# A change to a kernel

A Trainium2 kernel in raw Bass. Each change is traced through the code before it is run; then its result is given, and at the end why.

## The inputs

The reference program's inputs, by name, type and shape:

~~~text
L0_attn_x: float32 [2, 4096, 256]
L0_attn_Wq: float32 [256, 256]
L0_attn_Wk: float32 [256, 256]
L0_attn_Wv: float32 [256, 256]
L0_attn_Walpha: float32 [256, 16]
L0_attn_Wbeta: float32 [256, 16]
L0_attn_A_log: float32 [16]
L0_attn_dt_bias: float32 [16]
L0_attn_Wgate: float32 [256, 256]
L0_attn_Wout: float32 [256, 256]
L0_attn_rms_w: float32 [16]
L0_ffn_gate_w: float32 [32, 256]
L0_ffn_gate_b: float32 [32]
L0_ffn_w1: float32 [32, 257, 1024]
L0_ffn_w2: float32 [32, 1025, 256]
L0_c: float32 [2, 256]
L0_wmod: float32 [256, 1536]
L1_attn_q_w: float32 [256, 256]
L1_attn_q_b: float32 [256]
L1_attn_k_w: float32 [256, 256]
L1_attn_k_b: float32 [256]
L1_attn_v_w: float32 [256, 256]
L1_attn_v_b: float32 [256]
L1_attn_pk_w: float32 [256, 256]
L1_attn_pk_b: float32 [256]
L1_attn_pv_w: float32 [256, 256]
L1_attn_pv_b: float32 [256]
L1_ffn_gate_w: float32 [12, 256]
L1_ffn_expert_bias: float32 [12]
L1_ffn_w1: float32 [8, 512, 256]
L1_ffn_w2: float32 [8, 256, 512]
L1_c: float32 [2, 256]
L1_wmod: float32 [256, 1536]
~~~

## The kernel

This version passes the check below. Parts that the changes do not touch are left out, as marked.

~~~python
import concourse.bass as bass
from concourse import mybir
from concourse.alu_op_type import AluOpType as ALU
from contextlib import ExitStack
F32 = mybir.dt.float32
ACT = mybir.ActivationFunctionType
AX = mybir.AxisListType
AP = bass.AP
BATCH, SEQ, DIM = 2, 4096, 256
TOKENS = BATCH * SEQ
P = 128
HALVES = DIM // P
HEADS, HEAD = 16, 16
CHUNK = 16
# ... lines 15 to 17 left out
MODS = 6 * DIM
MOD_SA, MOD_CA, MOD_GA, MOD_SB, MOD_CB, MOD_GB = range(6)
START = 1
def at(signals):
    return signals + START
# ... lines 23 to 41 left out
class Chain:
    def __init__(self, engine, sem, start=0):
        self.engine, self.sem, self.start, self.steps = engine, sem, start, 0
        self.last = (sem, start)
    def wait(self):
        self.engine.wait_ge(self.last[0], at(self.last[1]))
    def done(self, instruction):
        self.steps += 1
        self.last = (self.sem, self.start + self.steps)
        return instruction.then_inc(self.sem, 1)
    def tell(self, instruction, sem, value):
        self.last = (sem, value)
        return instruction.then_inc(sem, 1)
def spread(ap, size):
    return ap.unsqueeze(len(ap.shape)).broadcast_to(list(ap.shape) + [size])
# ... lines 57 to 62 left out
def build_modulation(nc, d):
    with ExitStack() as ctx:
        sb = lambda name, shape: ctx.enter_context(nc.sbuf_tensor(name, shape, F32))
        sem = Semaphores(nc, ctx, "")
# ... lines 67 to 69 left out
        rows = sb("mod_rows", [BATCH, 2, MODS])
        tmp = sb("mod_tmp", [BATCH, 2, 2, DIM])
        out_ps = ctx.enter_context(nc.psum_tensor("mod_ps", [BATCH, 2, 4 * 512], F32))
# ... lines 73 to 75 left out
        with nc.Block() as block:
            @block.sync
            def _(sync):
# ... lines 79 to 82 left out
                for l in range(2):
                    for b in range(BATCH):
                        for g in range(GROUPS_PER_BATCH):
                            sync.dma_start(d["mod"][l, b * GROUPS_PER_BATCH + g:b * GROUPS_PER_BATCH + g + 1, :],
                                           rows[b:b + 1, l, :]).then_inc(stored, 16)
                all_steps = d["mod_steps"].shape[0]
                for step in range(all_steps):
                    b = step * BATCH // all_steps
                    sync.dma_start(d["mod_steps"][step:step + 1, :], rows[b:b + 1, 1, :]).then_inc(stored, 16)
                sync.wait_ge(stored, at(16 * (2 * GROUPS + all_steps)))
            @block.scalar
            def _(act):
# ... lines 95 to 97 left out
                for l in range(2):
                    ins = act.copy(rows[:, l, :], out_ps[:, l, 0:MODS])
                    ins.then_inc(copied, 1)
# ... lines 101 to 110 left out
            def _(vec):
# ... lines 112 to 117 left out
                for m in (MOD_GA, MOD_GB):
# ... lines 119 to 125 left out
                    ins = vec.tensor_tensor(part[:, :, m, :], tmp[:, 0], tmp[:, 1], ALU.mult)
                    if m == MOD_GB:
                        seq.tell(ins, gated, 1)
                    else:
                        seq.done(ins)
def layernorm_moments(vec, seq, x, stats, moments, scale_shift, tiles, variances_ready, variances_value):
# ... lines 132 to 145 left out
    seq.tell(vec.scalar_tensor_tensor(var, total, 1.0 / DIM, gap, ALU.mult, ALU.add), variances_ready, variances_value)
def layernorm_scale(vec, seq, x, moments, scale_shift, tiles, rooted, rooted_value, out=None):
# ... lines 148 to 151 left out
    for j in range(tiles):
        seq.done(vec.tensor_scalar(out[:, j, :], x[:, j, :], moments[:, 0, j:j + 1], scale_shift[:, 0, j:j + 1],
                                   ALU.subtract, ALU.mult))
def layernorm_steps(vec, seq, x, stats, moments, scale_shift, tiles, rooted, rooted_value, variances_ready, variances_value, out=None):
    layernorm_moments(vec, seq, x, stats, moments, scale_shift, tiles, variances_ready, variances_value)
    layernorm_scale(vec, seq, x, moments, scale_shift, tiles, rooted, rooted_value, out)
PROJ = 4 * DIM + 2 * HEADS
AB = 2 * HEADS
TILE_CHUNKS = P // CHUNK
TILES_OF_GROUP = CHUNK
TILES = TOKENS // P
PAIRS = CHUNK * CHUNK * HEADS
# ... lines 164 to 170 stand in the diff
    return dram[tile * P:(tile + 1) * P, :]
def build_delta_chunks(nc, d, gamma_last):
    T = CHUNK
    LN = 4
    LAST_A = TILES + 3
    B_AT, C_LAG = TILES_OF_GROUP + 4, TILES_OF_GROUP + 20
    GAMMA_AT = 6
    ITERATIONS = TILES + C_LAG + 1
    PAIR_ROW = 2 * PAIRS // T
    V, K, Q = 0, DIM, 2 * DIM
    with ExitStack() as ctx:
        sb = lambda name, shape: ctx.enter_context(nc.sbuf_tensor("dc_" + name, shape, F32))
        ps = lambda name, shape: ctx.enter_context(nc.psum_tensor("dc_" + name, shape, F32))
        sem = Semaphores(nc, ctx, "dc_")
        both = range(2)
        weights = sb("weights", [P, HALVES, PROJ])
        ident = sb("ident", [P, P])
# ... lines 188 to 194 left out
        scale = sb("scale", [P, 2, LN])
        hT = [sb(f"hT{i}", [P, HALVES, P]) for i in both]
        rows = [sb(f"rows{i}", [P, 4 * DIM]) for i in range(3)]
# ... lines 198 to 212 left out
        Z, AZ, EZ, SQ, W2, ACC, DT, ALPHA, BETA, GAMMA = range(10)
        last = sb("last", [P, HEADS, HEAD])
# ... lines 215 to 217 left out
        blocks = [sb(f"blocks{i}", [P, HEADS, 2, T]) for i in both]
# ... lines 219 to 225 left out
        consts, cleared, rate_ready = map(sem, ("consts", "cleared", "rate_ready"))
        x_in = [sem(f"x_in{i}") for i in both]
        order, order_b, var_ready, rooted, h_ready, turned, hT_ready = map(sem, ("order", "order_b", "var_ready", "rooted", "h_ready", "turned", "hT_ready"))
        vk_done, vk_copied, ab_done, ab_copied, qg_done, rows_ready = map(sem, ("vk_done", "vk_copied", "ab_done", "ab_copied", "qg_done", "rows_ready"))
        squared, small_ready, t2_done, qkT_ready, paired, half_ready, selected = map(sem, (
# ... lines 231 to 234 left out
        b_in, b_small_in, norms_rooted, beta_ready, z_ready, z_abs, z_exp, dt_ready, alpha_ready = map(sem, (
            "b_in", "b_small_in", "norms_rooted", "beta_ready", "z_ready", "z_abs", "z_exp", "dt_ready", "alpha_ready"))
        last_ready, last_turned, last_copied, fac_ready, solved, qkd_ready = map(sem, (
            "last_ready", "last_turned", "last_copied", "fac_ready", "solved", "qkd_ready"))
        fac_out, inverse_out, qkd_out = map(sem.from_zero, ("fac_out", "inverse_out", "qkd_out"))
        c_in = [sem(f"c_in{i}") for i in range(3)]
        blocks_ready, sides_ready, scaled, tile_solved, vw_copied = map(sem, ("blocks_ready", "sides_ready", "scaled", "tile_solved", "vw_copied"))
        out_done = [sem.from_zero(f"out_done{i}") for i in both]
        CONSTS = 16 * (5 + 4 * BATCH)
# ... lines 244 to 247 left out
        with nc.Block() as block:
            @block.sync
            def _(sync):
                def load_x(q):
                    if q >= 2:
                        sync.wait_ge(turned, at((q - 1) * LN))
# ... lines 254 to 267 left out
                def load_tile(c):
# ... lines 269 to 277 left out
                    sync.dma_start(c_rows[i][:, :], tile_rows(d["rows"], c)[:, 0:3 * DIM]).then_inc(c_in[i], 16)
                load_x(0)
                sync.dma_start(weights[:, :, :], d["w_proj"].rearrange("(k p) n -> p k n", p=P)).then_inc(consts, 16)
                sync.dma_start(ident[:, :], d["ident"]).then_inc(consts, 16)
# ... lines 282 to 301 left out
            def _(pool):
                def store_tile(n):
                    pool.wait_ge(rows_ready, at(n + 1))
                    pool.dma_start(tile_rows(d["rows"], n), rows[n % 3][:, :]).then_inc(rows_out[n % 3], 16)
# ... lines 306 to 313 left out
                for n in range(ITERATIONS):
# ... lines 315 to 322 left out
                    if m == TILES_OF_GROUP - 2:
                        pool.wait_ge(solved, at(g + 1))
# ... lines 325 to 337 left out
            def _(pe):
                pe.wait_ge(consts, at(CONSTS))
                def turn(n):
# ... lines 341 to 348 left out
                    mm.then_inc(turned, 1)
# ... lines 350 to 385 left out
                def turn_last(g, solves):
                    pe.wait_ge(last_ready, at(g + 1))
# ... lines 388 to 427 left out
            def _(act):
                act.wait_ge(consts, at(CONSTS))
                act.activation(rate[:, 1, :], rate[:, 0, :], ACT.Exp).then_inc(rate_ready, 1)
                def root(q):
                    act.wait_ge(var_ready, at(q + 1))
                    act.activation(scale[:, 1, :], scale[:, 0, :], ACT.Sqrt).then_inc(rooted, 1)
                def copy_turned(n):
                    act.wait_ge(turned, at(n + 1))
# ... lines 436 to 439 left out
                    for k in range(HALVES):
                        ins = act.activation(hT[n % 2][:, k, :], t1_ps[:, k * P:(k + 1) * P], ACT.Identity, bias=mod_T[:, b, 0, k:k + 1], scale=mod_T[:, b, 1, k:k + 1])
                    ins.then_inc(hT_ready, 1)
                def copy_vk(n):
# ... lines 444 to 448 left out
                    act.copy(rows[n % 3][:, 0:2 * DIM], rows_ps[:, :]).then_inc(vk_copied, 1)
                def copy_ab(n):
# ... lines 451 to 453 left out
                    act.copy(small_row[n % 2][:, 0:AB], t1_ps[:, 2 * P:2 * P + AB]).then_inc(ab_copied, 1)
                def copy_qkT(n):
# ... lines 456 to 459 left out
                    for par in range(2):
                        ins = act.activation(kz[n % 2][:, par, :, :].rearrange("p k t -> p (k t)"), t2_ps[:, 2 * P:4 * P], ACT.Copy, scale=parity[:, par:par + 1])
                    ins.then_inc(qkT_ready, 1)
                def copy_qg(n):
                    act.wait_ge(qg_done, at(n + 1))
                    act.copy(rows[n % 3][:, 2 * DIM:4 * DIM], rows_ps[:, :]).then_inc(rows_ready, 1)
                def square(n):
# ... lines 467 to 469 left out
                    act.activation(squares[n % 2][:, :], rows[n % 3][:, K:K + 2 * DIM], ACT.Square).then_inc(squared, 1)
                def take_first_half(m):
# ... lines 472 to 474 left out
                    act.activation(first_half[:, :].rearrange("p (n t) -> p n t", t=T), pair_ps[:, :, :].rearrange("p r (n c t) -> p (r n) c t", c=2, t=T)[:, :, 0, :],
                                   ACT.Copy, scale=parity[:, 0:1]).then_inc(half_ready, 1)
                def row(n):
                    return steps[:, n, :]
                def make_blocks(c):
# ... lines 480 to 482 left out
                    for par in range(2):
                        ins = act.activation(blocks[c % 2][:, :, par, :], inverse[c % 3][:, :, :], ACT.Copy, scale=parity[:, par:par + 1])
                    ins.then_inc(blocks_ready, 1)
                def copy_vw(c):
# ... lines 487 to 489 left out
                    act.copy(out[c % 2][:, 0:2 * DIM], solve_ps[:, :]).then_inc(vw_copied, 1)
                root(0)
                copy_turned(0)
                for n in range(ITERATIONS):
# ... lines 494 to 513 left out
                    if m == 1:
# ... lines 515 to 517 left out
                        act.activation(row(EZ), row(AZ), ACT.Exp, scale=-1.0).then_inc(z_exp, 1)
                    if m == 3:
                        act.wait_ge(dt_ready, at(g + 1))
                        act.activation(row(ALPHA), row(DT), ACT.Exp, scale=-1.0).then_inc(alpha_ready, 1)
                    if m == GAMMA_AT:
                        act.wait_ge(last_turned, at(g + 1))
                        act.copy(gamma_last[:, :, g * P:(g + 1) * P], solve_ps[:, 0:2 * P].rearrange("p (k c) -> p k c", k=HALVES)).then_inc(last_copied, 1)
# ... lines 525 to 529 left out
            def _(vec):
                vec.memset(decay[:, :], 0.0).then_inc(cleared, 1)
                vec.wait_ge(cleared, at(1))
                vec.memset(view(decay[:, :], [DIM + 1, T], [T, HEADS]), 1.0).then_inc(cleared, 1)
                vec.wait_ge(cleared, at(2))
                vec.wait_ge(consts, at(CONSTS))
# ... lines 536 to 546 left out
                def sum_squares(n):
# ... lines 548 to 550 left out
                    vec.tensor_reduce(small_row[n % 2][:, AB:2 * AB], squares[n % 2][:, :].rearrange("p (h e) -> p h e", e=HEAD), AX.X, ALU.add).then_inc(small_ready, 1)
                def select(m):
# ... lines 553 to 555 left out
                    for r in range(4):
# ... lines 557 to 559 left out
                        ins = vec.scalar_tensor_tensor(to, second, parity[:, 1:2], first, ALU.mult, ALU.add)
                    ins.then_inc(selected, 1)
                def heads(ap):
# ... lines 563 to 573 left out
                def sm(n):
                    return steps[:, n, :].rearrange("p (t h) -> p t h", t=T)
# ... lines 576 to 585 left out
                def invert_norms(g):
# ... lines 587 to 591 left out
                    seq_b.done(vec.tensor_scalar(roots[:, :, HEADS:AB], roots[:, :, HEADS:AB], HEAD ** -0.5, None, ALU.mult))
                def soft_plus(g):
                    vec.wait_ge(z_exp, at(g + 1))
                    seq_b.wait()
                    seq_b.done(vec.tensor_scalar(sm(SQ), sm(EZ), 2.0, None, ALU.add))
                    seq_b.wait()
                    seq_b.done(vec.reciprocal(sm(SQ), sm(SQ)))
                    seq_b.wait()
                    seq_b.done(vec.tensor_tensor(sm(SQ), sm(EZ), sm(SQ), ALU.mult))
                    seq_b.wait()
                    seq_b.done(vec.tensor_tensor(sm(W2), sm(SQ), sm(SQ), ALU.mult))
                    seq_b.wait()
                    seq_b.done(vec.tensor_scalar(sm(ACC), sm(W2), 1.0 / 15.0, None, ALU.mult))
                    for n in (13, 11, 9, 7, 5, 3):
                        seq_b.wait()
                        seq_b.done(vec.scalar_tensor_tensor(sm(ACC), sm(ACC), 1.0 / n, sm(W2), ALU.add, ALU.mult))
                    seq_b.wait()
                    seq_b.done(vec.scalar_tensor_tensor(sm(ACC), sm(ACC), 1.0, sm(SQ), ALU.add, ALU.mult))
                    seq_b.wait()
                    seq_b.done(vec.tensor_scalar(sm(Z), sm(Z), 0.0, None, ALU.max))
                    seq_b.wait()
                    seq_b.done(vec.scalar_tensor_tensor(sm(DT), sm(ACC), 2.0, sm(Z), ALU.mult, ALU.add))
                    seq_b.wait()
                    seq_b.tell(vec.tensor_tensor(sm(DT), sm(DT), rate[:, 1:2, :].broadcast_to([P, T, HEADS]), ALU.mult), dt_ready, g + 1)
                def decays(g):
                    vec.wait_ge(alpha_ready, at(g + 1))
                    if g > 0:
                        seq_b.wait()
                        seq_b.done(vec.memset(view(decay[:, :], [DIM + 1, T], [T, HEADS]), 1.0))
                    for lag in range(1, T):
                        seq_b.wait()
                        seq_b.done(vec.tensor_tensor(lag_v(decay, lag), view(decay[:, :], [DIM + 1, T - lag], [T, HEADS], offset=lag - 1),
                                                     sm(ALPHA)[:, lag:T, :], ALU.mult))
                    seq_b.wait()
                    seq_b.done(vec.tensor_tensor(sm(GAMMA), view(decay[:, :], [1, T], [T, HEADS]),
                                                 sm(ALPHA)[:, 0:1, :].broadcast_to([P, T, HEADS]), ALU.mult))
# ... lines 628 to 634 stand in the diff
                    vec.wait_ge(beta_ready, at(g + 1))
                    if g > 0:
                        vec.wait_ge(fac_out, 16 * g)
                    seq_b.wait()
                    seq_b.done(vec.tensor_tensor(rows_of_pairs(decay), rows_of_pairs(decay), spread(r_k, T), ALU.mult))
                    seq_b.done(vec.tensor_tensor(sm(SQ), sm(BETA), r_k, ALU.mult))
                    seq_b.done(vec.tensor_copy(f[0], sm(BETA)))
                    seq_b.done(vec.scalar_tensor_tensor(f[3], sm(GAMMA), -1.0, r_q, ALU.mult, ALU.mult))
                    seq_b.done(vec.tensor_copy(turned_view(1), r_q))
                    seq_b.wait()
                    seq_b.done(vec.tensor_scalar(turned_view(0), sm(SQ), -1.0, None, ALU.mult))
                    seq_b.done(vec.tensor_tensor(f[1], sm(SQ), sm(GAMMA), ALU.mult))
# ... lines 647 to 657 left out
                def eliminate(g, r):
# ... lines 659 to 665 left out
                    ins = vec.tensor_tensor(rest, rest, product, ALU.add)
                    if r == T - 2:
                        seq_b.tell(ins, solved, g + 1)
                    else:
                        seq_b.done(ins)
                def weigh_queries(g, step):
# ... lines 672 to 674 left out
                    else:
                        seq_b.wait()
                        seq_b.tell(vec.tensor_tensor(rows_of_pairs(qkd), rows_of_pairs(qkd), over_rows(1), ALU.mult), qkd_ready, g + 1)
# ... lines 678 to 701 left out
                        select((n - 4) // 2)
                    if 0 <= n - 1 < TILES:
                        sum_squares(n - 1)
                    if n % LN == 2 and n // LN + 1 < TILES // LN:
                        normalize(n // LN + 1)
                    c = n - C_LAG
                    if 0 <= c < TILES:
                        scale_tile(c)
                    g, m = group_at(n)
                    if m is not None:
                        work_on_group(g, m)
                vec.wait_ge(scaled, at(TILES))
# ... lines 714 to 733 stand in the diff
        consts, cleared = map(sem, ("consts", "cleared"))
# ... lines 735 to 741 stand in the diff
        state_ready = [sem(f"state_ready{b}") for b in range(BATCH)]
        primed = sem("primed")
        decay_ready = [sem(f"decay_ready{b}") for b in range(BATCH)]
# ... lines 745 to 771 stand in the diff
                            sync.dma_start(k_rows[i][rows_of(u), b, :, :],
                                           vw_c[b, bass.ds(tile, 1), :, :, 2 * DIM + unit_column(u):2 * DIM + unit_column(u) + WIDTH].rearrange("a t c f -> (a t) c f")).then_inc(rows_in[i], 16)
                            sync.dma_start(u_rows[i][rows_of(u), b, :, :],
                                           vw_c[b, bass.ds(tile, 1), :, :, unit_column(u):unit_column(u) + WIDTH].rearrange("a t c f -> (a t) c f")).then_inc(rows_in[i], 16)
                def store(tile, i):
                    for b in range(BATCH):
                        sync.dma_start(uqs_v[:, bass.ds(tile * N + b * (CHUNKS // BATCH), N), :], solved[i][:, b, :, :]).then_inc(out_done[i], 16)
                def tile_pair(ii, left):
                    for i in both:
                        tile = ii * 2 + i
                        for b in range(BATCH):
                            sync.wait_ge(state_written[b], at((tile + 1) * N))
                        if left > 3 + i:
                            load_wq(tile + 3, 1 - i)
                        if left > 2 + i:
                            load(tile + 2, i)
                        store(tile, i)
                for i in both:
                    load_wq(i, i)
                    load(i, i)
                sync.wait_ge(turned, at(SETS))
                load_wq(2, 0)
                with sync.Fori(0, PAIR - 2) as ii:
                    tile_pair(ii, 6)
                tile_pair(PAIR - 2, 4)
                tile_pair(PAIR - 1, 2)
                for i in both:
# ... lines 799 to 855 stand in the diff
                        act.wait_ge(gammas_ready, at((tile + 1) * BATCH))
                        for c in range(N):
# ... lines 858 to 868 stand in the diff
                with act.Fori(0, PAIR - 1) as ii:
                    tile_pair(ii, more=True)
                tile_pair(PAIR - 1, more=False)
            @block.vector
# ... lines 873 to 890 stand in the diff
                        vec.wait_ge(rows_in[i], at((ii + 1) * LOADS))
                        vec.wait_ge(out_done[i], at(ii * STORES))
                        for c in range(N):
                            for b in range(BATCH):
                                vec.wait_ge(state_read[b], at(tile * N + c + 1))
                                vec.tensor_tensor(solved[i][:, b, c, :], u_rows[i][:, b, c, :], read_ps[b][:, 0:WIDTH], ALU.subtract).then_inc(u_ready[b], 1)
                            if c == TAKE_AT and (more or i == 0):
# ... lines 898 to 905 stand in the diff
                for n in range(SETS):
                    copy_turned(0, 0, n)
                with vec.Fori(0, PAIR - 1) as ii:
                    tile_pair(ii, more=True)
                tile_pair(PAIR - 1, more=False)
BATCH_TILES = SEQ // P
def flat(tile):
    return tile.rearrange("p t f -> p (t f)")
def build_delta_outputs(nc, d):
    T = CHUNK
    LATE = T // 2
    VEC_STEPS = 13
    FIRST_LOADS = 16 * (1 + 2 * UNITS)
    with ExitStack() as ctx:
        sb = lambda name, shape: ctx.enter_context(nc.sbuf_tensor("do_" + name, shape, F32))
        ps = lambda name, shape: ctx.enter_context(nc.psum_tensor("do_" + name, shape, F32))
        sem = Semaphores(nc, ctx, "do_")
        ident = sb("ident", [P, P])
        w_out = sb("w_out", [P, HALVES, DIM])
        rms_w = sb("rms_w", [P, HEAD])
        both = range(2)
# ... lines 927 to 939 left out
        consts, order, gate_silu, gate_scaled, rms_ready, rms_rooted, o_ready = map(sem, (
            "consts", "order", "gate_silu", "gate_scaled", "rms_ready", "rms_rooted", "o_ready"))
        turned, oT_ready, projected, y_used, x_ready = map(sem, ("turned", "oT_ready", "projected", "y_used", "x_ready"))
# ... lines 943 to 945 left out
        with nc.Block() as block:
            @block.sync
            def _(sync):
                sync.dma_start(ident[:, :], d["ident"]).then_inc(consts, 16)
                sync.dma_start(w_out[:, :, :], d["w_out"].rearrange("(k p) n -> p k n", p=P)).then_inc(consts, 16)
                sync.dma_start(rms_w[:, :], d["rms_w"].partition_broadcast(P)).then_inc(consts, 16)
                def load(g):
                    i = g % 2
                    sync.dma_start(qkd[i][:, :], chunk_rows(d["qkd"], g)).then_inc(first_in[i], 16)
                    for a, tile in enumerate((u, o)):
                        for n in range(UNITS):
                            sync.dma_start(tile[i][:, :, unit_column(n):unit_column(n) + WIDTH], unit_rows(d["uqs"][:, a], n, g * P, P)).then_inc(first_in[i], 16)
                    sync.dma_start(gate[i][:, :, :], d["rows"].rearrange("(g p t) f -> g p t f", g=GROUPS, p=P)[g, :, :, 3 * DIM:4 * DIM]).then_inc(rows_in[i], 16)
# ... lines 959 to 972 left out
            def _(act):
                with act.Fori(0, GROUPS // 2) as r:
                    for parity in both:
# ... lines 976 to 980 left out
                        for j in range(T):
                            act.wait_ge(turned, at(g * T + j + 1))
                            act.wait_ge(projected, at(g * T + j - 1 if j >= 2 else g * T))
                            act.copy(flat(oT[j % 2][:, :, :]), tr_ps[j % 2][:, 0:2 * P]).then_inc(oT_ready, 1)
            @block.gpsimd
            def _(pool):
                pool.wait_ge(consts, at(48))
                with pool.Fori(0, GROUPS // 2) as r:
                    for parity in both:
                        g = r * 2 + parity
                        pool.wait_ge(gate_silu, at(g + 1))
                        rows = gate[parity][:, :, :].rearrange("p t (h e) -> p (t h) e", e=HEAD)
                        pool.tensor_tensor(rows, rows, rms_w[:, :].unsqueeze(1).broadcast_to([P, T * HEADS, HEAD]), ALU.mult).then_inc(gate_scaled, 1)
            @block.tensor
            def _(pe):
                pe.wait_ge(consts, at(48))
                with pe.Fori(0, GROUPS // 2) as r:
                    for parity in both:
# ... lines 999 to 1010 left out
                        for j in range(T + 1):
                            if j < T:
# ... lines 1013 to 1015 left out
                                mm.then_inc(turned, 1)
# ... lines 1017 to 1067 left out
EXPERTS, TOP, HIDDEN = 32, 8, 1024
HC = HIDDEN // P
def build_token_choice(nc, d, merged, chosen):
    T = CHUNK
# ... lines 1072 to 1075 left out
    with ExitStack() as ctx:
        sb = lambda name, shape: ctx.enter_context(nc.sbuf_tensor("tc_" + name, shape, F32))
        ps = lambda name, shape: ctx.enter_context(nc.psum_tensor("tc_" + name, shape, F32))
        sem = Semaphores(nc, ctx, "tc_")
        both = range(2)
        ident = sb("ident", [P, P])
# ... lines 1082 to 1106 left out
        consts, order, shifted, weights_ready, var_ready, rooted, h_ready, turned, hT_ready = map(sem, (
            "consts", "order", "shifted", "weights_ready", "var_ready", "rooted", "h_ready", "turned", "hT_ready"))
        routed, logits_out, peak_ready, exp_done, chosen_ready, chosen_turned, chosen_copied, part_done, part_ready, summed, merged_out = map(sem, (
            "routed", "logits_out", "peak_ready", "exp_done", "chosen_ready", "chosen_turned", "chosen_copied", "part_done", "part_ready", "summed", "merged_out"))
        x_in = [sem(f"x_in{i}") for i in both]
        CONSTS = 16 * (4 + BATCH + 4 * BATCH)
        sem.start()
        with nc.Block() as block:
            @block.sync
            def _(sync):
# ... lines 1117 to 1121 left out
                sync.dma_start(ident[:, :], d["ident"]).then_inc(consts, 16)
# ... lines 1123 to 1134 left out
            def _(pe):
                pe.wait_ge(consts, at(CONSTS))
# ... lines 1137 to 1140 left out
                def turn(q, half):
# ... lines 1142 to 1148 left out
                    mm.then_inc(turned, 1)
# ... lines 1150 to 1192 left out
            def _(act):
                act.wait_ge(consts, at(CONSTS))
# ... lines 1195 to 1197 left out
                def copy_turned(q):
                    for half in range(2):
                        n = q * 2 + half
                        act.wait_ge(turned, at(n + 1))
                        if q >= 2:
                            act.wait_ge(routed, at(q - 1))
                        act.copy(hT[q % 2][:, :, half * 2 * P:(half + 1) * 2 * P], tr_ps[n % 2][:, :].rearrange("p (k t) -> p k t", k=HALVES)).then_inc(hT_ready, 1)
# ... lines 1205 to 1225 left out
                for n in range(GROUPS):
# ... lines 1227 to 1230 left out
                    act.copy(chosen_T[:, i * T:(i + 1) * T, :].rearrange("p t e -> p (t e)"), ch_ps[n % 2][:, :]).then_inc(chosen_copied, 1)
            @block.vector
            def _(vec):
                vec.wait_ge(consts, at(CONSTS))
# ... lines 1235 to 1242 left out
                def normalize(g):
# ... lines 1244 to 1249 left out
                    for j in range(T):
                        ins = vec.tensor_scalar(h[:, g, j, :], x[g % 2][:, j, :], moments[:, 0, j:j + 1], ss[:, 0, j:j + 1], ALU.subtract, ALU.mult)
# ... lines 1252 to 1292 left out
def build_experts(nc, d, merged, expert_out):
# ... lines 1294 to 1297 left out
    with ExitStack() as ctx:
        sb = lambda name, shape: ctx.enter_context(nc.sbuf_tensor("ex_" + name, shape, F32))
        ps = lambda name, shape: ctx.enter_context(nc.psum_tensor("ex_" + name, shape, F32))
        sem = Semaphores(nc, ctx, "ex_")
        both = range(2)
# ... lines 1303 to 1308 left out
        rows = sb("rows", [P, HIDDEN])
# ... lines 1310 to 1315 left out
        consts, cleared, picked_ready, up_done, rows_ready, rows_turned, h_ready, gelu_ready, down_done, outs_ready, outs_turned, finished = map(sem, (
# ... lines 1317 to 1410 left out
    T = CHUNK
    with ExitStack() as ctx:
        sb = lambda name, shape: ctx.enter_context(nc.sbuf_tensor("sc_" + name, shape, F32))
        ps = lambda name, shape: ctx.enter_context(nc.psum_tensor("sc_" + name, shape, F32))
        sem = Semaphores(nc, ctx, "sc_")
# ... lines 1416 to 1478 left out
STEP = NT * P
STEPS = SEQ // STEP
ALL_STEPS = BATCH * STEPS
# ... lines 1482 to 1488 left out
ZERO_TILES = 4
# ... lines 1490 to 1505 left out
def build_window_attention(nc, d, logits):
# ... lines 1507 to 1510 left out
    with ExitStack() as ctx:
        sb = lambda name, shape, dt=F32: ctx.enter_context(nc.sbuf_tensor("wa_" + name, shape, dt))
        ps = lambda name, shape: ctx.enter_context(nc.psum_tensor("wa_" + name, shape, F32))
        sem = Semaphores(nc, ctx, "wa_")
        ident = sb("ident", [P, P])
# ... lines 1516 to 1524 left out
        both = range(2)
# ... lines 1526 to 1561 left out
        consts, cleared, order, var_ready, rooted, h_ready = map(sem, ("consts", "cleared", "order", "var_ready", "rooted", "h_ready"))
        h_in, x_in, x_out = ([sem(f"{n}{i}") for i in both] for n in ("h_in", "x_in", "x_out"))
        turned, hT_ready, wide_done, wide_out, carried, v_done, v_used, o_done, o_used = map(sem, (
# ... lines 1565 to 1568 left out
        CONSTS = 16 * 15
# ... lines 1570 to 1573 left out
        with nc.Block() as block:
            @block.sync
            def _(sync):
                for tile, name in ((ident, "ident"), (ones, "ones"), (means, "means"), (nears, "nears"), (col_bias, "col_bias"),
                                   (band, "band"), (keep, "keep")):
# ... lines 1579 to 1617 left out
            def _(pe):
                pe.wait_ge(consts, at(CONSTS))
                pe.wait_ge(cleared, at(CLEARED))
                def turn(it, i):
# ... lines 1622 to 1719 left out
            def _(act):
# ... lines 1721 to 1740 left out
                def copy_wide(it, i, n):
                    act.wait_ge(wide_done, at(it * WIDE + n + 1))
                    m = n % 2
                    if n < 2:
                        ins = act.copy(phT[:, m, 1:1 + STEP], wide_ps[m][:, :])
                    else:
                        which = (n - 2) // 2
                        to = (qT[i][:, m, :], kT[i][:, m, WINDOW:WINDOW + STEP], pT[i][:, m, :])[which]
                        ins = act.activation(to, wide_ps[m][:, :], ACT.Identity, bias=col_bias[:, which, m:m + 1])
# ... lines 1750 to 1778 left out
                for n in range(SLOT_TILES // ZERO_TILES):
                    rows = d["xs"][n * ZERO_TILES * P:(n + 1) * ZERO_TILES * P, :]
# ... lines 1781 to 1807 left out
            def _(vec):
# ... lines 1809 to 1922 left out
                last = ALL_STEPS - 1
# ... lines 1924 to 1934 left out
        sb = lambda name, shape, dt=F32: ctx.enter_context(nc.sbuf_tensor("sl_" + name, shape, dt))
        ps = lambda name, shape: ctx.enter_context(nc.psum_tensor("sl_" + name, shape, F32))
        sem = Semaphores(nc, ctx, "sl_")
        before = sb("before", [P, P])
# ... lines 1939 to 1962 left out
        consts, order, either_ready, counted, gap_ready, gap_exp, found = map(sem, (
            "consts", "order", "either_ready", "counted", "gap_ready", "gap_exp", "found"))
# ... lines 1965 to 2071 left out
        sb = lambda name, shape, dt=F32: ctx.enter_context(nc.sbuf_tensor("dp_" + name, shape, dt))
        sem = Semaphores(nc, ctx, "dp_")
# ... lines 2074 to 2117 left out
def build_slot_experts(nc, d, route):
    tile_expert = route["tile_expert"]
    AHEAD = 2
    with ExitStack() as ctx:
        sb = lambda name, shape, dt=F32: ctx.enter_context(nc.sbuf_tensor("se_" + name, shape, dt))
        ps = lambda name, shape: ctx.enter_context(nc.psum_tensor("se_" + name, shape, F32))
        sem = Semaphores(nc, ctx, "se_")
        both = range(2)
        ident = sb("ident", [P, P])
# ... lines 2127 to 2135 left out
        consts = sem("consts")
# ... lines 2137 to 2253 left out
def build_combine(nc, d, route):
    slots, shares, pass_w = route["slots"], route["shares"], route["pass_w"]
    VEC_STEPS, PREPARE_STEPS = 30, 2
    with ExitStack() as ctx:
        sb = lambda name, shape, dt=F32: ctx.enter_context(nc.sbuf_tensor("cb_" + name, shape, dt))
        sem = Semaphores(nc, ctx, "cb_")
        both = range(2)
# ... lines 2261 to 2266 left out
        cleared, order, to_ready, passed = map(sem, ("cleared", "order", "to_ready", "passed"))
# ... lines 2268 to 2339 left out
        sb = lambda name, shape, dt=F32: ctx.enter_context(nc.sbuf_tensor("mx_" + name, shape, dt))
# ... lines 2341 to 2365 left out
def constants():
# ... lines 2367 to 2375 left out
    tables = {
        "ident": np.eye(P),
        "block_mask": np.tile(np.kron(np.eye(WIDTH // HEAD), np.ones((HEAD, HEAD))), (P // WIDTH, 1)),
# ... lines 2379 to 2437 left out
~~~

## The check

Each version is built for the chip and then run in the instruction-level simulator with its race detector on. The run must end, and the outputs must be finite and agree with the reference within bounds. A version can fail by a data race, a semaphore race, a deadlock, NaN or inf, wrong values, a read of memory that it has not written, or a refusal by the build. The simulator fills memory that was never written with NaN and refuses most reads of bytes that still belong to an earlier tile.

## Change 1, to the kernel above

~~~diff
--- before.py
+++ after.py
@@ -164,7 +164,9 @@
 UNITS, WIDTH = 4, 64
 QUAD = P // UNITS
 def unit_column(u):
-    return (u % HALVES) * P + (u // HALVES) * WIDTH
+    return u * WIDTH
+def slot_columns(rows, s):
+    return rows.rearrange("p (u s e) -> p u s e", u=UNITS, s=HALVES)[:, :, s, :]
 def unit_rows(dram, u, chunk, count):
     return dram[u, :, bass.ds(chunk, count), :].rearrange("t c f -> c t f")
 def tile_rows(dram, tile):
@@ -628,7 +630,12 @@
                     seq_b.wait()
                     if g > 0:
                         vec.wait_ge(last_turned, at(g))
-                    seq_b.tell(vec.tensor_copy(last[:, :, :], spread(sm(GAMMA)[:, T - 1, :], HEAD)), last_ready, g + 1)
+                    for s in range(HALVES):
+                        heads = sm(GAMMA)[:, T - 1, :].rearrange("p (u s j) -> p u s j", u=UNITS, s=HALVES)[:, :, s, :]
+                        copy = vec.tensor_copy(last[:, s * HEADS // HALVES:(s + 1) * HEADS // HALVES, :].rearrange("p (u j) e -> p u j e", u=UNITS), spread(heads, HEAD))
+                        if s == 0:
+                            seq_b.done(copy)
+                    seq_b.tell(copy, last_ready, g + 1)
                 def factors(g):
                     r_k, r_q = roots[:, :, 0:HEADS], roots[:, :, HEADS:AB]
                     f = [fac[:, :, n * HEADS:(n + 1) * HEADS] for n in range(4)]
@@ -714,20 +721,22 @@
 BATCH_TILES = SEQ // P
 def build_state_scan(nc, d, gamma_last):
     N = TILE_CHUNKS
+    BLOCK = 2 * HEAD
+    SIDES = WIDTH // BLOCK
     with ExitStack() as ctx:
         sb = lambda name, shape: ctx.enter_context(nc.sbuf_tensor("ss_" + name, shape, F32))
         ps = lambda name, shape: ctx.enter_context(nc.psum_tensor("ss_" + name, shape, F32))
         sem = Semaphores(nc, ctx, "ss_")
         both = range(2)
         ident = sb("ident", [P, P])
-        block_mask = sb("block_mask", [P, WIDTH])
+        block_mask = sb("block_mask", [P, BLOCK])
         wq_rows = [sb(f"wq_rows{i}", [P, BATCH, 2, DIM]) for i in both]
         k_rows = [sb(f"k_rows{i}", [P, BATCH, N, WIDTH]) for i in both]
         u_rows = [sb(f"u_rows{i}", [P, BATCH, N, WIDTH]) for i in both]
         solved = [sb(f"solved{i}", [P, BATCH, N, WIDTH]) for i in both]
-        wq = [sb(f"wq{i}", [P, BATCH, UNITS, N, 2 * CHUNK]) for i in both]
+        wq = [sb(f"wq{i}", [P, BATCH, HALVES, N, 2 * CHUNK]) for i in both]
         gammas = [sb(f"gammas{i}", [P, BATCH, HALVES, N]) for i in both]
-        state = [sb(f"state{b}", [P, HALVES, WIDTH]) for b in range(BATCH)]
+        state = [sb(f"state{b}", [P, HALVES, BLOCK]) for b in range(BATCH)]
         turn_ps = [ps(f"turn_ps{i}", [P, HALVES, 2 * P]) for i in both]
         read_ps = [ps(f"read_ps{b}", [P, 512]) for b in range(BATCH)]
         write_ps = [ps(f"write_ps{b}", [P, HALVES, 512]) for b in range(BATCH)]
@@ -735,7 +744,7 @@
         rows_in = [sem(f"rows_in{i}") for i in both]
         wq_in = [sem(f"wq_in{i}") for i in both]
         out_done = [sem(f"out_done{i}") for i in both]
-        turned, wq_low, wq_high, gammas_ready = map(sem, ("turned", "wq_low", "wq_high", "gammas_ready"))
+        turned, wq_first, wq_second, gammas_ready = map(sem, ("turned", "wq_first", "wq_second", "gammas_ready"))
         state_read = [sem(f"state_read{b}") for b in range(BATCH)]
         u_ready = [sem(f"u_ready{b}") for b in range(BATCH)]
         state_written = [sem(f"state_written{b}") for b in range(BATCH)]
@@ -745,27 +754,37 @@
         vw_v = d["vw"].rearrange("(b i p) f -> b i p f", b=BATCH, p=P)
         vw_c = d["vw"].rearrange("(b i c t) f -> b i t c f", b=BATCH, c=N, t=CHUNK)
         PAIR = BATCH_TILES // 2
-        WQ_LOADS = 2 * BATCH * 16
+        WQ_LOADS = 2 * BATCH * SIDES * 16
         LOADS = 2 * UNITS * BATCH * 16
         STORES = BATCH * 16
         uqs_v = d["uqs"].rearrange("u a t c f -> (u a t) c f")
         SETS = BATCH * 2
+        CONSTS = (1 + P // BLOCK) * 16
         TURN_AT, COPY_AT, TAKE_AT = 1, 2, 7
         def rows_of(u):
             return slice(u * QUAD, u * QUAD + CHUNK)
-        def side_of(u):
-            return slice(u // HALVES * WIDTH, (u // HALVES + 1) * WIDTH)
+        def group_of(u):
+            return slice(u * BLOCK, (u + 1) * BLOCK)
+        def columns_of(s):
+            return slice(s * BLOCK, (s + 1) * BLOCK)
+        def blocks():
+            for s in range(SIDES):
+                for u in range(UNITS):
+                    yield u, s
         sem.start()
         with nc.Block() as block:
             @block.sync
             def _(sync):
                 sync.dma_start(ident[:, :], d["ident"]).then_inc(consts, 16)
-                sync.dma_start(block_mask[:, :], d["block_mask"]).then_inc(consts, 16)
-                sync.wait_ge(cleared, at(4))
+                for g in range(P // BLOCK):
+                    sync.dma_start(block_mask[g * BLOCK:(g + 1) * BLOCK, :], d["block_mask"][g * BLOCK:(g + 1) * BLOCK, columns_of(g % SIDES)]).then_inc(consts, 16)
+                sync.wait_ge(cleared, at(2))
                 def load_wq(tile, i):
                     for b in range(BATCH):
-                        sync.dma_start(wq_rows[i][:, b, 0, :], vw_v[b, bass.ds(tile, 1), :, DIM:2 * DIM].rearrange("a p f -> (a p) f")).then_inc(wq_in[i], 16)
-                        sync.dma_start(wq_rows[i][:, b, 1, :], vw_v[b, bass.ds(tile, 1), :, 3 * DIM:4 * DIM].rearrange("a p f -> (a p) f")).then_inc(wq_in[i], 16)
+                        for n in range(2):
+                            rows = vw_v[b, bass.ds(tile, 1), :, (2 * n + 1) * DIM:(2 * n + 2) * DIM].rearrange("a p f -> (a p) f")
+                            for s in range(SIDES):
+                                sync.dma_start(wq_rows[i][:, b, n, s * P:(s + 1) * P].rearrange("p (u e) -> p u e", u=UNITS), slot_columns(rows, s)).then_inc(wq_in[i], 16)
                 def load(tile, i):
                     for b in range(BATCH):
                         for u in range(UNITS):
@@ -799,57 +818,54 @@
                     sync.wait_ge(out_done[i], at(PAIR * STORES))
             @block.tensor
             def _(pe):
-                pe.wait_ge(consts, at(32))
+                pe.wait_ge(consts, at(CONSTS))
                 def turn(tile, i, pair, n, k):
                     if n == 0 and k == 0:
                         pe.wait_ge(wq_in[i], at((pair + 1) * WQ_LOADS))
                     if n >= 2 and k == 0:
-                        pe.wait_ge(wq_low, at(tile * SETS + n - 1))
-                        pe.wait_ge(wq_high, at(tile * SETS + n - 1))
+                        pe.wait_ge(wq_first, at(tile * SETS + n - 1))
+                        pe.wait_ge(wq_second, at(tile * SETS + n - 1))
                     mm = pe.transpose(turn_ps[n % 2][:, k, 0:P], wq_rows[i][:, n // 2, n % 2, k * P:(k + 1) * P], ident[:, :])
                     if k == HALVES - 1:
                         mm.then_inc(turned, 1)
                 def tile_pair(ii, more):
                     for i in both:
                         tile = ii * 2 + i
-                        pe.wait_ge(wq_low, at((tile + 1) * SETS))
-                        pe.wait_ge(wq_high, at((tile + 1) * SETS))
+                        pe.wait_ge(wq_first, at((tile + 1) * SETS))
+                        pe.wait_ge(wq_second, at((tile + 1) * SETS))
                         for c in range(N):
                             turning = TURN_AT <= c < TURN_AT + SETS and (more or i == 0)
                             for b in range(BATCH):
                                 pe.wait_ge(state_ready[b], at(tile * N + c + 1))
-                                for u in range(UNITS):
-                                    k = u % HALVES
-                                    mm = pe.matmul(read_ps[b][u * QUAD:(u + 1) * QUAD, 0:WIDTH], wq[i][:, b, u, c, :], state[b][:, k, :], start=True, stop=True, skip_group_check=True)
+                                for u, s in blocks():
+                                    mm = pe.matmul(read_ps[b][u * QUAD:(u + 1) * QUAD, columns_of(s)], wq[i][group_of(u), b, s, c, :], state[b][group_of(u), s, :], start=True, stop=True, skip_group_check=True)
                                 mm.then_inc(state_read[b], 1)
                             if turning:
                                 turn(tile + 1, 1 - i, ii + i, c - TURN_AT, 0)
                             for b in range(BATCH):
                                 pe.wait_ge(decay_ready[b], at(tile * N + c + 1))
                                 pe.wait_ge(u_ready[b], at(tile * N + c + 1))
-                                for u in range(UNITS):
-                                    k = u % HALVES
-                                    mm = pe.matmul(write_ps[b][side_of(u), k, 0:WIDTH], k_rows[i][rows_of(u), b, c, :], solved[i][rows_of(u), b, c, :], start=False, stop=True, skip_group_check=True)
+                                for u, s in blocks():
+                                    mm = pe.matmul(write_ps[b][group_of(u), s, 0:BLOCK], k_rows[i][rows_of(u), b, c, columns_of(s)], solved[i][rows_of(u), b, c, columns_of(s)], start=False, stop=True, skip_group_check=True)
                                 mm.then_inc(state_written[b], 1)
                             if turning:
                                 turn(tile + 1, 1 - i, ii + i, c - TURN_AT, 1)
                 for b in range(BATCH):
                     pe.wait_ge(state_ready[b], at(1))
                     for k in range(HALVES):
-                        mm = pe.matmul(write_ps[b][:, k, 0:WIDTH], ident[:, :], state[b][:, k, :], start=True, stop=True, skip_group_check=True)
+                        mm = pe.matmul(write_ps[b][:, k, 0:BLOCK], ident[:, :], state[b][:, k, :], start=True, stop=True, skip_group_check=True)
                 mm.then_inc(primed, 1)
                 for n in range(SETS):
                     for k in range(HALVES):
                         turn(0, 0, 0, n, k)
-                with pe.Fori(0, PAIR - 1) as ii:
-                    tile_pair(ii, more=True)
-                tile_pair(PAIR - 1, more=False)
+                for ii in range(PAIR):
+                    tile_pair(ii, more=ii + 1 < PAIR)
             @block.scalar
             def _(act):
                 def copy_turned(tile, i, n):
                     act.wait_ge(turned, at(tile * SETS + n + 1))
-                    act.copy(wq[i][side_of(0), n // 2, 0:HALVES, :, n % 2 * CHUNK:(n % 2 + 1) * CHUNK],
-                             turn_ps[n % 2][side_of(0), :, 0:P].rearrange("p k (c t) -> p k c t", c=N)).then_inc(wq_low, 1)
+                    act.copy(wq[i][0:WIDTH, n // 2, :, :, n % 2 * CHUNK:(n % 2 + 1) * CHUNK],
+                             turn_ps[n % 2][0:WIDTH, :, 0:P].rearrange("p k (c t) -> p k c t", c=N)).then_inc(wq_first, 1)
                 def tile_pair(ii, more):
                     for i in both:
                         tile = ii * 2 + i
@@ -858,11 +874,10 @@
                             for b in range(BATCH):
                                 act.wait_ge(state_ready[b], at(tile * N + c + 1))
                                 for k in range(HALVES):
-                                    ins = act.activation(write_ps[b][:, k, 0:WIDTH], state[b][:, k, :], ACT.Copy, scale=gammas[i][:, b, k, c:c + 1])
+                                    ins = act.activation(write_ps[b][:, k, 0:BLOCK], state[b][:, k, :], ACT.Copy, scale=gammas[i][:, b, k, c:c + 1])
                                 ins.then_inc(decay_ready[b], 1)
                             if COPY_AT <= c < COPY_AT + SETS and (more or i == 0):
                                 copy_turned(tile + 1, 1 - i, c - COPY_AT)
-                act.wait_ge(cleared, at(4))
                 for n in range(SETS):
                     copy_turned(0, 0, n)
                 act.wait_ge(primed, at(1))
@@ -873,18 +888,17 @@
             def _(vec):
                 for i in both:
                     vec.memset(u_rows[i][:, :, :, :], 0.0).then_inc(cleared, 1)
-                    vec.memset(wq[i][:, :, :, :, :], 0.0).then_inc(cleared, 1)
                 for b in range(BATCH):
                     vec.memset(state[b][:, :, :], 0.0).then_inc(state_ready[b], 1)
-                vec.wait_ge(consts, at(32))
+                vec.wait_ge(consts, at(CONSTS))
                 def take_gammas(tile, i, used):
                     for b in range(BATCH):
                         vec.wait_ge(decay_ready[b], at(used * N))
                         vec.tensor_copy(gammas[i][:, b, :, :], gamma_last[:, :, bass.ds(tile * N + b * (CHUNKS // BATCH), N)]).then_inc(gammas_ready, 1)
                 def copy_turned(tile, i, n):
                     vec.wait_ge(turned, at(tile * SETS + n + 1))
-                    vec.tensor_copy(wq[i][side_of(HALVES), n // 2, HALVES:UNITS, :, n % 2 * CHUNK:(n % 2 + 1) * CHUNK],
-                                    turn_ps[n % 2][side_of(HALVES), :, 0:P].rearrange("p k (c t) -> p k c t", c=N)).then_inc(wq_high, 1)
+                    vec.tensor_copy(wq[i][WIDTH:P, n // 2, :, :, n % 2 * CHUNK:(n % 2 + 1) * CHUNK],
+                                    turn_ps[n % 2][WIDTH:P, :, 0:P].rearrange("p k (c t) -> p k c t", c=N)).then_inc(wq_second, 1)
                 def tile_pair(ii, more):
                     for i in both:
                         tile = ii * 2 + i
@@ -898,8 +912,8 @@
                                 take_gammas(tile + 1, 1 - i, tile)
                             for b in range(BATCH):
                                 vec.wait_ge(state_written[b], at(tile * N + c + 1))
-                                vec.tensor_tensor(state[b][:, :, :], write_ps[b][:, :, 0:WIDTH],
-                                                  block_mask[:, :].unsqueeze(1).broadcast_to([P, HALVES, WIDTH]), ALU.mult).then_inc(state_ready[b], 1)
+                                vec.tensor_tensor(state[b][:, :, :], write_ps[b][:, :, 0:BLOCK],
+                                                  block_mask[:, :].unsqueeze(1).broadcast_to([P, HALVES, BLOCK]), ALU.mult).then_inc(state_ready[b], 1)
                             if COPY_AT <= c < COPY_AT + SETS and (more or i == 0):
                                 copy_turned(tile + 1, 1 - i, c - COPY_AT)
                 take_gammas(0, 0, 0)
~~~

### Trace

1. Hunks in order.
- `unit_column` becomes `u*64`; new `slot_columns` views 256 columns as (u=4, s=2, e=32).
- `decays`: the copy into `last` becomes two permuted copies; `order_b`-style chain `seq_b` gains one step per group.
- `BLOCK=32`, `SIDES=2`; `block_mask` [P,32], `wq` [P,2,2,8,32], `state` [P,2,32]; `wq_low/high` renamed.
- `WQ_LOADS=128`, `CONSTS=80`; four mask DMAs; `cleared` wait 2; `load_wq` split per side.
- PE: 8 read and 8 update matmuls per (c, b), the read ones on 32-partition operands; `Fori` unrolled.
- ACT/DVE: widths 32, `wq` memset and `act.wait_ge(cleared, at(4))` removed.

2. Counts. `consts`: 1 ident + 4 mask DMAs = 80 = `(1 + P // BLOCK) * 16`. `wq_in[i]`: 2 batches × 2 n × 2 s × 16 = 128 per load. `cleared`: two `u_rows` memsets remain, sync waits `at(2)`. `wq_first`/`wq_second` still rise once per set, 4 per tile. Unrolled PE loop: PAIR=16, `more` is true for ii 0..14 and false for 15, the same trips as before. All counts agree.

3. Layout. Is every operand in the same permutation? `wq_rows` column s*128+u*32+e holds original column u*64+s*32+e. Transpose k=s puts it on partition u*32+e. `last[:, s*8+u*2+j, :]` holds head u*4+s*2+j, whose columns are u*64+s*32+j*16.., so after `turn_last` (body left out) partition u*32+j*16+e of half s matches. Mask: source value at (r, c) is 1 when (r%64)//16 == c//16; for g=1, rows 32..63, columns 32..63 give a 2×2 block diagonal; g=2 rows 64..95 wrap to 0..31 with columns 0..31. `k_rows`, `u_rows` and the reader in `build_delta_outputs` all use the new `unit_column`. The mapping holds throughout.

4. `decays` neighbours. Both copies read `sm(GAMMA)` after `seq_b.wait()` and write disjoint halves of `last`. `last_ready` rides on the second copy only; the Trainium skill (PSUM — Partial Sum Buffer) gives VectorE a strict FIFO queue, and the first copy is on that queue ahead of it. `done` then `tell` leaves `last` pointing at `last_ready`; a later `done` uses `steps` already raised, so the chain count stays exact. Each access pattern has three free dims. The `last_turned` wait precedes both copies.

5. Removed `wq` memset. ACT writes partitions 0..63, DVE 64..127, both k, all 8 c, columns n%2*16..+16, batch n//2; n=0..3 covers the whole tile. PE waits `(tile+1)*SETS` on both semaphores before reading. No unwritten byte is read. The ACT wait on `cleared` guarded only that memset. ACT and DVE read one bank of `turn_ps` (2×256 fp32 = 2 KiB) on different quadrants, which is allowed.

6. Read matmuls, c=0, b=0. Order from `blocks()`: (0,0),(1,0),(2,0),(3,0),(0,1)...(3,1). Matmul (u,s) takes `wq` and `state` from partitions 32u..32u+31 (K=32, M=32) and writes `read_ps[b]` partitions 32u..32u+31, columns 32s..32s+31. Tile positions are (0,0),(32,32),(64,64),(96,96); starts 0/32/64/96 are legal per the Trainium skill (TensorE: Matmul & The Clock Gate). `read_ps[b]` is [P,512] fp32, one bank.

7. Do two row tiles share a bank? Before the change these matmuls contracted over all 128 partitions, a single row tile. Now four different row tiles write the one bank `read_ps[b]` back to back, with no wait and only the last carrying `then_inc`. The PSUM page quotes the vendor that different row tiles cannot access one bank at the same time and that software must synchronize them; its measured collision is for one bank × quadrant. Here quadrant u is written only by row tile u, for s=0 and s=1 alike. The vendor's wording names the whole bank; the measured unit is bank × quadrant. `start=True` on (u,1) clears the bits of (u,0) but not its data, and nothing accumulates there.

8. Update matmuls decide how step 7 is weighed. In the old code `rows_of(u)` starts at 32u, so these were already row-tiled: u=0 wrote bank k=0, partitions 0..63; u=2 wrote bank k=0, partitions 64..127, unsynchronized. Different row tiles in one bank on different quadrants therefore passed the check, which fixes the unit as bank × quadrant. New code: (u,s) writes bank s of `write_ps[b]`, quadrant u, from row tile u (K=16, M=32, N=32). Each bank × quadrant has exactly one row tile. Steps 7 and 8 close on `group_of(u)` equalling the quadrant of `rows_of(u)`.

9. Tiling-mode neighbours. Update matmuls (32-row tiles) are followed by `turn`, a full-array transpose into `turn_ps`, a separate bank. The priming matmul (K=128) writes `write_ps[b]` all quadrants; the first update follows it through `primed` → ACT → `decay_ready`. Ordered by semaphores.

10. Written bits. Priming with `start=True` per bank k sets columns 0..31 on all four quadrants; `write_ps[b]` is 2×512 fp32, one bank per k, so k=1 does not clear k=0. No later `start=True` touches these banks (reads go to `read_ps`, transposes to `turn_ps`). ACT overwrites data with state×gamma, leaving bits set, and `start=False` adds. Banks: 2+2+4 = 8, unchanged.

11. Cross-engine order. Trip t=tile*8+c: PE read waits `state_ready ≥ t+1`; DVE's read of `read_ps` for t−1 precedes its `state_ready` increment, and PE waited `u_ready` for t−1 earlier. ACT writes `write_ps` after `state_ready` t+1, which is DVE's read of it. PE update waits `decay_ready` and `u_ready`. DVE overwrites `state` after `state_written`, after PE and ACT reads. Last trip t=255 needs `state_ready` 256: one memset plus 255 updates. `read_ps[b][:, 0:64]` is fully written by the 8 matmuls.

12. DMAs. `slot_columns` gives 128-byte contiguous runs, 128×4 descriptors per DMA; s=0 and s=1 write disjoint halves. Mask DMAs write disjoint 32-partition ranges, all counted before DVE reads. The dynamic `bass.ds` view is rearranged once more; the split of f is regular. SBUF use shrinks. Unrolling gives about 256×32 matmuls, with static semaphore values equal to the former loop values.

13. Weighing. No count, layout or ordering fault appears. The riskiest new access is the four row tiles writing `read_ps[b]` without waits; it closes on `read_ps[b][u * QUAD:(u + 1) * QUAD, columns_of(s)]` paired with `group_of(u)`, one row tile per bank × quadrant. The remaining exposure is a whole-bank reading of the row-tile rule, or a build refusal of a tile at position (96,96). The forecast is a pass.

Verdict before the run: it passes the check (chance of passing: 62 in 100).

### Result

The version passed the check. It also gave the right result on a Trainium2 chip.

## Why change 1 passed

A near version failed with a data race:

~~~text
PsumBankConflict: PSUM bank conflict (core 0): Activation READ(ss_turn_ps0) and the earlier DVE READ(ss_turn_ps0) both use PSUM bank 0, partitions 0-31, and nothing orders them: the earlier instruction is DVE instruction #906 and engine Activation is only synchronized with DVE instructions through #903.
Prior Instruction I-17416 : DVE TensorCopy wait:S[ss_turned]>=2 out=[dt.float32@ss_wq0_set+256:[[1024, 128], [32, 8], [1, 16]]] in=[dt.float32@ss_turn_ps0_set+256:[[512, 128], [1, 128]]]  update:S[ss_wq_second]++1
[cut]
~~~

From that version to this one (the hunks that bear on the fault; 6 others are left out):

~~~diff
--- before.py
+++ after.py
@@ -855,13 +859,12 @@
                     for k in range(HALVES):
                         turn(0, 0, 0, n, k)
-                with pe.Fori(0, PAIR - 1) as ii:
-                    tile_pair(ii, more=True)
-                tile_pair(PAIR - 1, more=False)
+                for ii in range(PAIR):
+                    tile_pair(ii, more=ii + 1 < PAIR)
             @block.scalar
             def _(act):
                 def copy_turned(tile, i, n):
                     act.wait_ge(turned, at(tile * SETS + n + 1))
-                    act.copy(wq[i][:, n // 2, 0, :, n % 2 * CHUNK:(n % 2 + 1) * CHUNK],
-                             turn_ps[n % 2][:, 0, 0:P].rearrange("p (c t) -> p c t", c=N)).then_inc(wq_first, 1)
+                    act.copy(wq[i][0:WIDTH, n // 2, :, :, n % 2 * CHUNK:(n % 2 + 1) * CHUNK],
+                             turn_ps[n % 2][0:WIDTH, :, 0:P].rearrange("p k (c t) -> p k c t", c=N)).then_inc(wq_first, 1)
                 def tile_pair(ii, more):
                     for i in both:
@@ -895,6 +898,6 @@
                 def copy_turned(tile, i, n):
                     vec.wait_ge(turned, at(tile * SETS + n + 1))
-                    vec.tensor_copy(wq[i][:, n // 2, 1, :, n % 2 * CHUNK:(n % 2 + 1) * CHUNK],
-                                    turn_ps[n % 2][:, 1, 0:P].rearrange("p (c t) -> p c t", c=N)).then_inc(wq_second, 1)
+                    vec.tensor_copy(wq[i][WIDTH:P, n // 2, :, :, n % 2 * CHUNK:(n % 2 + 1) * CHUNK],
+                                    turn_ps[n % 2][WIDTH:P, :, 0:P].rearrange("p k (c t) -> p k c t", c=N)).then_inc(wq_second, 1)
                 def tile_pair(ii, more):
                     for i in both:
~~~

The scan's two `copy_turned` functions run on ScalarE and VectorE. Each waits only on `turned`, so nothing orders one against the other. `turn_ps[n % 2]` is [P, 2, 256] fp32, 2 KiB per partition, one bank.

The deciding rule comes from the Trainium skill (PSUM — Partial Sum Buffer): two engines on the same bank × 32-partition quadrant collide, reads against reads and disjoint columns included, while different quadrants of one bank run clean.

This version splits by partition. ScalarE reads `turn_ps[n % 2][0:WIDTH, :, 0:P]`, quadrants 0 and 1, and VectorE reads `turn_ps[n % 2][WIDTH:P, :, 0:P]`, quadrants 2 and 3. The original kernel was protected the same way, by `side_of(0)` and `side_of(HALVES)`.

The near version split by `k`: `turn_ps[n % 2][:, 0, 0:P]` and `turn_ps[n % 2][:, 1, 0:P]`, each over all 128 partitions. The message matches. I-17416 is the VectorE copy at offset +256 (k=1) with 128 partitions, and it updates `ss_wq_second`. The Activation read of `ss_turn_ps0` is the k=0 copy, the only ScalarE read of that tensor. Both cover partitions 0-31 of bank 0. Message and skill page agree, so that overlap can harm a chip run when the two reads fall together in time.

The trace in hindsight. The forecast was right. Step 5 held the deciding fact: ACT and DVE read one bank of `turn_ps` "on different quadrants". Step 13 ranked the row tiles on `read_ps[b]` as riskiest instead; steps 7 and 8 closed that, one row tile per quadrant. Step 3 rested on the left-out body of `turn_last`. Step 8 leaned on the old code passing the check, which settles nothing about the chip; the skill measures the row-tile collision only within one bank × quadrant and the vendor's wording names the whole bank, so on the chip the support is this version's correct run. The pass settles the doubts about a build refusal at (96,96) and a whole-bank check, and the chip run gave the right result.

To carry over. When two engines share the evacuation of one PSUM tile with no wait between them, work out the tile's bytes per partition. If both parts lie in one 2 KiB bank, they must cover different 32-partition quadrants, since disjoint columns still collide.
